# A change to a kernel

A Trainium2 kernel in raw Bass. Each change is traced through the code before it is run; then its result is given, and at the end why.

## The inputs

From the reference program:

~~~python
kernel_name = 'mk_decoder_preln_d1_seqx_r8_217c9c'
~~~

The reference program's inputs, by name, type and shape:

~~~text
x: float32 [64, 128, 128]
ctx_1024: float32 [64, 77, 128]
mask_BxSxS2_if1: int32 [64, 128, 77]
L0_attn_Wq: float32 [128, 128]
L0_attn_Wk: float32 [128, 128]
L0_attn_Wv: float32 [128, 128]
L0_attn_Wff: float32 [128, 128]
L0_attn_bff: float32 [128]
L0_xattn_Wq: float32 [128, 128]
L0_xattn_bq: float32 [128]
L0_xattn_Wk: float32 [128, 128]
L0_xattn_bk: float32 [128]
L0_xattn_Wv: float32 [128, 128]
L0_xattn_bv: float32 [128]
L0_xattn_Wo: float32 [128, 128]
L0_xattn_bo: float32 [128]
L0_ffn_Wp: float32 [128, 128]
L0_ffn_sim_matrix: float32 [8, 128]
L0_ffn_temperature: float32 []
L0_ffn_W1: float32 [8, 128, 512]
L0_ffn_b1: float32 [8, 512]
L0_ffn_W2: float32 [8, 512, 128]
L0_ffn_b2: float32 [8, 128]
~~~

## The kernel

This version passes the check below. Parts that the changes do not touch are left out, as marked.

~~~python
import concourse.bass as bass
from concourse import mybir
from contextlib import ExitStack
from math import exp, prod
F32 = mybir.dt.float32
F32R = mybir.dt.float32r
BF16 = mybir.dt.bfloat16
I32 = mybir.dt.int32
U32 = mybir.dt.uint32
ALU = mybir.AluOpType
ACT = mybir.ActivationFunctionType
AX = mybir.AxisListType
B, S, D = 64, 128, 128
SC = 77
H, DH = 16, 8
E, F = 8, 512
NS = 4
NB = B // NS
T = NS * S
TC = NS * SC
FC = F // 128
NPAIR = 6
KS = NPAIR * DH
NG = 2
HG = H // NG
GP = 64
KM = GP + KS + 3
CS = SC + KS
# ... lines 29 to 34 stand in the diff
LN_EPS = 1e-5
TS = 512
TQ = TS // 128
DW = D + 2
REGION = B * S + TS
NT = 2 * B * S // TS + E - 1
SPARE = E - 1
RP = B * S // 128
# ... lines 43 to 49 left out
UNITS = 4 * NS
LEAD = 1
STEPS = UNITS + LEAD + 2
BANK = {"q": 0, "k": 0, "cq": 1, "ck": 1, "m": 0, "cm": 0}
VW = 32
OW = VW // NG
# ... lines 56 to 60 left out
NY = 4
# ... lines 62 to 64 left out
class Steps:
    def __init__(self, sem, per, base=0):
        self.sem, self.per, self.base = sem, per, base
    def val(self, block, k=None):
        return block * self.per + (self.base + (self.per if k is None else k))
def program(nc, x, ctx_in, mask, Wq, Wk, Wv, Wff, bff, xWq, xbq, xWk, xbk, xWv, xbv, xWo, xbo,
            Wp, WpT, sim, temp, W12, out):
    ctx = ExitStack()
    with ctx:
# ... lines 74 to 80 left out
        def sem(name, per=1):
            return Steps(ctx.enter_context(nc.semaphore(name)), per)
        def dram(name, shape, dt=F32):
            return nc.dram_tensor(name, shape, dt, kind="Internal").ap()
        x_v = x.rearrange("(n s) p d -> n p s d", s=NS)
        ctx_v = ctx_in.rearrange("(n s) p d -> n p s d", s=NS)
        mask_v = mask.rearrange("(n s) k p -> n k s p", s=NS)
# ... lines 88 to 95 stand in the diff
        mhalf, euler = sb("mhalf", [128, NS]), sb("euler", [128, NS])
        iota8 = sb("iota8", [128, E])
        w_q, w_k, w_v, w_ff = (sb(n, [128, 128]) for n in ("w_q", "w_k", "w_v", "w_ff"))
# ... lines 99 to 110 left out
        big = sb("big", [128, 4, NS * H * VW])
        vaug, cvaug = ([big[:, k + i].rearrange("p (q g w) -> p q g w", g=NG, w=VW) for i in range(2)] for k in (0, 2))
        qkbig = sb("qkbig", [128, 4 * HG * T], BF16)
        cbig = sb("cbig", [128, 2 * H * (TC + T)], BF16)
# ... lines 115 to 119 left out
        cin = sa("cin", [SC, NS, D])
        mk = sa("mk", [SC, NS, S], I32)
        mbT = sa("mbT", [SC, T], BF16)
# ... lines 123 to 125 left out
        xnT = {n: sa(f"xnT_{n}", [128, T]) for n in ("1", "2", "3")}
        cT = sa("cT", [128, TC])
# ... lines 128 to 132 left out
        parts = {n: sa(f"parts_{n}", [128, 3, T], BF16) for n in ("q", "k", "cq")}
        parts["ck"] = sa("parts_ck", [128, 3, TC], BF16)
        parts["m"] = parts["cm"] = sa("parts_m", [3 * H, T], BF16)
        place = {n: (2, 1, 0) if n in ("k", "ck") else (0, 1, 2) for n in parts}
        rest = {n: sa(f"rest_{n}", [128, T]) for n in ("q", "k")}
        rest["cq"] = rest["q"]
        rest["ck"] = sa("rest_ck", [128, TC])
        def stacks(tile, at, rows, heads, cols):
            return [tile[0:rows, at + i * heads * cols:at + (i + 1) * heads * cols].rearrange("p (h t) -> p h t", h=heads)
                    for i in range(2)]
        qs, ks = stacks(qkbig, 0, KM, HG, T), stacks(qkbig, 2 * HG * T, KM, HG, T)
        cks, cqs = stacks(cbig, 0, CR, H, TC), stacks(cbig, 2 * H * TC, CR, H, T)
        negm = {n: sa(f"negm_{n}", [128, NS, H]) for n in ("m", "cm")}
        left = sa("left", [128, NS, H])
        third_m = sa("third_m", [128, NS, 3, H], BF16)
        probs = [sa(f"probs{i}", [128, T]) for i in range(4)]
        oT = dict.fromkeys("sc", sa("oT", [128, NO, T]))
        rden = {n: sa(f"rden_{n}", [128, NS, H]) for n in ("s", "c")}
        on = dict.fromkeys("sc", sa("on", [128, NS, H, DH]))
        onT = dict.fromkeys("sc", sa("onT", [128, T]))
# ... lines 153 to 182 left out
        row = [sb(f"row{i}", [128, TQ], I32) for i in range(NY)]
# ... lines 184 to 187 left out
        const_in = sem("const_in")
        ident_ok = sem("ident_ok")
        preset = {n: sem(f"preset_{n}") for n in ("ck", "v", "cv")}
        ones_in = sem("ones_in", 32)
        gate_set, gate_mm, gate_ev = sem("gate_set"), sem("gate_mm"), sem("gate_ev")
# ... lines 193 to 200 left out
        ONE = ("x1T", "x2T", "x3T", "cT", "q", "k", "v", "cq", "ck", "cv", "m", "cm", "onT_s", "onT_c",
               "y_s", "y_c", "pj0", "pj1", "rank")
        filled = {n: sem(f"{n}_filled") for n in ONE}
        drained = {n: sem(f"{n}_drained") for n in ONE}
        for n in ("s", "c"):
            filled[f"oTT_{n}"] = sem(f"oTT_{n}_filled", NO)
            drained[f"oTT_{n}"] = sem(f"oTT_{n}_drained", NO)
        part1 = {n: sem(f"{n}_part1") for n in ("q", "k", "cq", "ck")}
# ... lines 209 to 211 left out
        dumped = {n: sem(f"{n}_dumped", 16) for n in ("q", "k", "cq", "ck")}
        stacked = {n: sem(f"{n}_stacked", 16 * c) for n, c in
                   {"q": NG * len(RUNS), "k": NG * len(RUNS), "cq": NG * len(RUNS), "ck": NG * len(RUNS), "m": NG * 3, "cm": 3}.items()}
        max_f = {n: sem(f"{n}_sc_filled", UNITS) for n in ("m", "cm")}
# ... lines 216 to 231 left out
        wh_ok, wl_ok, vl_ok = follow(part1["q"], 1), follow(drained["q"], 1), sem("vl_ok", 2)
# ... lines 233 to 236 left out
        xT_f, xh_ok, xl_ok = follow(filled["k"], 1), follow(part1["k"], 1), follow(drained["k"], 1)
# ... lines 238 to 240 left out
        filled["xT"], drained["xT"] = xT_f, xl_ok
        filled["back"], drained["back"] = back_f, yo_ok
        y12_in = [follow(s, 32) for s in [x_in, xa_in, c_in, mk_in] + [stacked[n] for n in ("q", "k", "cq", "ck")]]
        first_sum, both_sum = follow(max_ok["m"], 1), follow(max_ok["cm"], 1)
        x3_in, out_st = follow(stacked["m"], 16), sem("out_st", 16)
        CONSTS = [(w_q, Wq), (w_k, Wk), (w_v, Wv), (w_ff, Wff), (cw_q, xWq), (cw_k, xWk), (cw_v, xWv), (cw_o, xWo),
# ... lines 247 to 251 left out
        widths = dict(cnt=E, full=E, tls=E, ends=E, used=E + 1, over=E, pre=E, rest_rows=E, base_i=E, first=1, cum=E * E,
                      more=E * (B * S // TS), past=NT * E, red=NT, iota2=NT, tab_f=2 * NT)
# ... lines 254 to 275 left out
        def on_(b):
            return not isinstance(b, int) or 0 <= b < NB
        def steps(engine, body, after={}):
            for t in range(-3, NB + 2):
                body(t, t % 2)
                if t in after:
                    after[t]()
# ... lines 283 to 285 left out
        def spare_tile(k):
            row = E * REGION + k * TS
            return xs_d[row:row + TS].rearrange("(p c) w -> p c w", c=TQ)
        with nc.Block() as block:
            @block.sync
            def _(sp):
                def constants():
                    for dst, src in CONSTS[::2]:
# ... lines 294 to 300 stand in the diff
                                 ones[0:3, 0:cols].unsqueeze(1).broadcast_to([3, HG * NS, cols])).then_inc(ones_in.sem, 16)
                def stack(n, b, dst):
                    sp.wait_ge(dumped[n].sem, dumped[n].val(b))
                    for g in range(NG):
                        if n == "k" and b < 2:
                            sp.wait_ge(ident_ok.sem, 7)
                            ones_under(n, dst, GP * g + KS, slice(0, HG))
# ... lines 308 to 314 stand in the diff
                    if n == "ck" and b < 2:
                        for g in range(NG):
                            ones_under(n, dst, CS, slice(g * HG, (g + 1) * HG))
# ... lines 318 to 324 stand in the diff
                    sp.wait_ge(drained["m"].sem, drained["m"].val(b))
                    for g in range(NG):
                        for c in range(3):
                            row, head = GP * g + KS + c, H * c + HG * g
                            sp.dma_start(dst[row:row + 1, :, :], parts["m"][head:head + HG, :]).then_inc(stacked["m"].sem, 16)
                def body(t, par):
                    if on_(t - 1):
                        for n, dst in (("ck", cks), ("cq", cqs)):
                            wait_block(sp, st_f["c"], t - 3)
                            stack_cross(n, t - 1, dst[1 - par])
# ... lines 335 to 337 left out
                    if on_(t - 3):
                        sp.wait_ge(drained["y_c"].sem, drained["y_c"].val(t - 3))
# ... lines 340 to 343 left out
                    if on_(t):
                        wait_block(sp, stacked["ck"], t - 1)
                        sp.nop(nofuse=True)
                        dump("ck", t)
                    if on_(t + 3):
                        wait_block(sp, ln_ok["1"], t + 2)
                        sp.dma_start(xin[:], x_v[t + 3]).then_inc(x_in.sem, 16)
                    if on_(t + 2):
                        for n, dst in (("q", qs), ("k", ks)):
# ... lines 353 to 359 stand in the diff
                        sp.dma_start(xagain[:], x_v[t + 1]).then_inc(xa_in.sem, 16)
                    if t == NB - 1:
                        load(0)
                        load(1)
                    if on_(t):
                        dump("cq", t)
# ... lines 366 to 415 left out
                steps(sp, body, {-3: constants, 0: lambda: spares(1, 3), 1: lambda: spares(3, 5),
                                 2: lambda: spares(5, SPARE)})
                for i in range(LATE + 2, NT):
# ... lines 419 to 421 left out
                    if i == 8:
                        sp.wait_ge(drained["y_c"].sem, drained["y_c"].val(NB - 1))
# ... lines 424 to 437 left out
            def _(pool):
# ... lines 439 to 492 left out
                def twin(b, row):
                    pool.wait_ge(ln_ok["3"].sem, ln_ok["3"].val(b))
                    nc.gpsimd.tensor_copy(row[:, :, 1, 0:D], row[:, :, 0, 0:D]).then_inc(twin_ok.sem, 1)
# ... lines 496 to 537 left out
                def body(t, par):
                    if on_(t - 2):
                        shares("cm", t - 2)
                    if on_(t):
                        wait_block(pool, drained["y_s"], t - 1)
# ... lines 543 to 548 left out
                    if on_(t - 1):
                        if t == 1:
                            pool.wait_ge(gate_set.sem, 7)
                        wait_block(pool, drained["y_c"], t - 3)
                        pool.wait_ge(drained["y_s"].sem, drained["y_s"].val(t - 1))
# ... lines 554 to 562 left out
                    if on_(t):
                        third("ck", t)
                    if on_(t + 2):
                        pool.wait_ge(drained["k"].sem, drained["k"].val(t + 2))
                        nc.gpsimd.tensor_copy(parts["k"][:, 1, :], rest["k"][:]).then_inc(part2["k"].sem, 1)
# ... lines 568 to 590 left out
                    if on_(t):
# ... lines 592 to 596 left out
                        third("cq", t)
                def places():
                    for tile in cks:
                        nc.gpsimd.tensor_copy(tile[0:SC].rearrange("p h (s k) -> p (h s) k", k=SC),
                                              identb[0:SC, 0:SC].unsqueeze(1).broadcast_to([SC, H * NS, SC]))\
                            .then_inc(preset["ck"].sem, 1)
                def numbers():
                    pool.wait_ge(const_in.sem, 16 * len(CONSTS))
                    pool.wait_ge(gate_set.sem, 4)
                    nc.gpsimd.tensor_tensor(out=sim_rn[:], in0=sim_ss[:], in1=mhalf[0:E, 0:1], op=ALU.pow)\
                        .then_inc(iotas.sem, 1)
                    nc.gpsimd.iota(iota_r[:], pattern=[[REGION, E]], base=0, channel_multiplier=0,
                                   allow_small_or_imprecise_dtypes=True).then_inc(iotas.sem, 1)
                    nc.gpsimd.iota(iota_k[:], pattern=[[TS, S * B // TS]], base=0, channel_multiplier=0,
# ... lines 611 to 619 stand in the diff
                    nc.gpsimd.memset(empty, 0.0).then_inc(fill_ok.sem, 1)
                    pool.wait_ge(fill_ok.sem, 2)
                    nc.gpsimd.iota(empty[:, :, D].bitcast(I32), pattern=[[1, TQ]], base=2 * B * S, channel_multiplier=TQ)\
                        .then_inc(fill_ok.sem, 1)
                steps(pool, body, {-2: numbers, -1: first_spare})
# ... lines 625 to 649 left out
                    for c in range(TQ):
                        scatter(i, c)
            @block.scalar
# ... lines 653 to 659 stand in the diff
                def first(n, b, bias=None):
                    p = parts[n]
                    act.wait_ge(filled[n].sem, filled[n].val(b))
                    src = wb[BANK[n]][0:p.shape[0], 0:p.shape[2]]
                    if bias is None:
                        i = nc.scalar.activation(p[:, place[n][0], :], src, ACT.Copy)
                    else:
                        i = nc.scalar.activation(p[:, place[n][0], :], src, ACT.Identity, bias=bias[:, 0:1])
                    i.then_inc(part1[n].sem, 1)
                def fold(b, dst):
# ... lines 670 to 675 stand in the diff
                def normalise(n, b, src, s):
                    if s == 0:
                        act.wait_ge(ln_nm[n].sem, ln_nm[n].val(b))
# ... lines 679 to 681 left out
                def attend(n, b, rows, scale, between):
                    for u in range(STEPS):
# ... lines 684 to 692 left out
                        between(u)
# ... lines 694 to 698 left out
                def body(t, par):
                    def in_x(u):
                        if 2 <= u < 2 + NS and on_(t + 2):
                            normalise("1", t + 2, xin, u - 2)
                        if u == 4 and on_(t - 3):
                            evac(onT["c"][:], "onT_c", t - 3, 1)
                        if u == 5 and t >= NB and on_(t - 2):
                            evac(parts["cm"][:], "cm", t - 2, 0, rows=3 * H)
                        if u == (5 if t < NB else 7) and on_(t - 1):
                            if t == 1:
                                act.wait_ge(preset["cv"].sem, 4)
                            act.wait_ge(filled["cv"].sem, filled["cv"].val(t - 1))
                            nc.scalar.activation(in_pair(cvaug[1 - par])[0:SC, :, :, 0:DH],
                                                 wb[0][0:SC, :].rearrange("p (q g i) -> p q g i", g=NG, i=DH),
                                                 ACT.Copy).then_inc(drained["cv"].sem, 1)
                        if u == 7 and t < NB and on_(t - 2):
                            evac(parts["cm"][:], "cm", t - 2, 0, rows=3 * H)
                        if u == (8 if t < NB else 6) and on_(t - 2):
                            fold(t - 2, cqs[par])
                        if u == 8 and on_(t + 2):
# ... lines 719 to 724 stand in the diff
                            wait_block(act, dumped["ck"], t - 1)
                            first("ck", t, bk_c)
                        if u == 12 and on_(t + 2):
                            second("q", t + 2)
                        if u == 13 and on_(t + 2):
                            first("k", t + 2)
                        if u == 13 and on_(t):
                            second("ck", t)
                    def in_y(u):
                        if 0 <= u < 0 + NS and on_(t - 3) and t <= NB:
                            norm3(t - 3, u)
                        if u == 4 and on_(t):
                            evac(onT["s"][:], "onT_s", t, 1)
                        if u == gate_of(t)["turned"] and on_(t - 3):
# ... lines 739 to 744 stand in the diff
                            normalise("2", t, x2, u - 10)
                        if u == 13 and on_(t + 2):
                            if t + 2 == 0:
                                act.wait_ge(preset["v"].sem, 4)
                            act.wait_ge(filled["v"].sem, filled["v"].val(t + 2))
                            nc.scalar.activation(in_pair(vaug[par])[:, :, :, 0:DH],
                                                 wb[0][:].rearrange("p (q g i) -> p q g i", g=NG, i=DH),
                                                 ACT.Copy).then_inc(drained["v"].sem, 1)
# ... lines 753 to 756 left out
                        if u == 17 and on_(t):
                            first("cq", t, bq_c)
# ... lines 759 to 762 left out
                    attend("s", t, 128, float(D) ** -0.5, in_x)
                    if t in BURSTS:
                        burst(*BURSTS[t])
                    attend("c", t - 2, SC, float(DH) ** -0.5, in_y)
                    if on_(t):
                        second("cq", t)
# ... lines 769 to 773 left out
                def squares(b, half):
# ... lines 775 to 782 left out
                    nc.scalar.activation(graw[:, 2 * half:2 * half + 2, :], raw, ACT.Copy)\
                        .then_inc(drained[n].sem, 1)
# ... lines 785 to 810 left out
                def tile(i, before, behind, between=None):
                    act.wait_ge(bias_ok.sem, bias_ok.val(i))
                    for c in range(FC):
# ... lines 814 to 818 left out
                        if c == 0 and behind is not None:
                            split_w(behind)
                        if c == 1 and behind is not None:
                            high(behind)
                        if c == 1 and before is not None:
                            add_b2(before)
                        if between is not None:
                            between(i, c)
# ... lines 827 to 834 left out
                def gate():
# ... lines 836 to 839 left out
                steps(act, body, {-1: gate})
# ... lines 841 to 861 left out
            def _(dve):
                def ones_beside(tiles, n, rows):
                    for tile in tiles:
                        nc.vector.memset(tile, 0.0).then_inc(preset[n].sem, 1)
# ... lines 866 to 875 stand in the diff
                        i = nc.vector.bn_stats(lnst[n][:, s, :], src[:, s, :])
                    i.then_inc(ln_st[n].sem, 1)
                    dve.wait_ge(ln_st[n].sem, ln_st[n].val(b, 1))
# ... lines 879 to 882 left out
                def remainder(n, b, bias=None):
                    p, r = parts[n], rest[n]
                    dve.wait_ge(part1[n].sem, part1[n].val(b))
                    src = wb[BANK[n]][0:p.shape[0], 0:p.shape[2]]
                    if bias is None:
                        i = nc.vector.tensor_tensor(out=r[:], in0=src, in1=p[:, place[n][0], :], op=ALU.subtract)
                    else:
                        i = nc.vector.scalar_tensor_tensor(out=r[:], in0=src, scalar=bias[:, 0:1], in1=p[:, place[n][0], :],
                                                           op0=ALU.add, op1=ALU.subtract)
                    i.then_inc(drained[n].sem, 1)
                def maxima(n, b, cols, between):
                    for u in range(STEPS):
                        if on_(b) and u < UNITS:
                            s, half, g = u // 4, u // 2 % 2, u % 2
                            dve.wait_ge(max_f[n].sem, max_f[n].val(b, u + 1))
# ... lines 898 to 904 stand in the diff
                    v = wb[out_bank(b, k)][:].rearrange("p (h w) -> p h w", w=OW)
                    r = rden[n][:, half].rearrange("p s h -> p (s h)")
                    nc.vector.reciprocal(r, v[:, :, DH]).then_inc(rden_ok[n].sem, 1)
                    dve.wait_ge(rden_ok[n].sem, rden_ok[n].val(b, k + 1))
                    nc.vector.tensor_tensor(out=on[n][:, half].rearrange("p s h i -> p (s h) i"), in0=v[:, :, 0:DH],
                                            in1=r.unsqueeze(2).broadcast_to([128, 2 * H, DH]),
                                            op=ALU.mult).then_inc(drained[key].sem, 1)
                def add_residual(n, b, res, dst):
# ... lines 913 to 916 left out
                    nc.vector.tensor_tensor(out=dst[:], in0=wb[1][:].rearrange("p (s d) -> p s d", s=NS), in1=res[:],
                                            op=ALU.add).then_inc(drained[k].sem, 1)
                    dve.wait_ge(drained[k].sem, drained[k].val(b))
                def choose(b):
                    dve.wait_ge(drained["pj0"].sem, drained["pj0"].val(b))
                    dve.wait_ge(drained["pj1"].sem, drained["pj1"].val(b))
# ... lines 923 to 937 left out
                def mark(b):
# ... lines 939 to 941 left out
                    nc.vector.tensor_tensor(out=eq[:].rearrange("p s k e -> p (s k) e"),
                                            in0=iota8[:].unsqueeze(1).broadcast_to([128, 2 * NS, E]),
# ... lines 944 to 959 left out
                def route(b):
# ... lines 961 to 966 left out
                    nc.vector.tensor_tensor(out=base[:], in0=base[:], in1=bank[:, NS * E:(NS + 1) * E], op=ALU.add)\
                        .then_inc(drained["rank"].sem, 1)
# ... lines 969 to 977 left out
                def masks(b, dst, k):
# ... lines 979 to 983 left out
                    nc.vector.tensor_copy(dst[0:SC, k * n:(k + 1) * n, :], mbT[:].unsqueeze(1).broadcast_to([SC, n, T]))\
                        .then_inc(mask_ok.sem, 1)
                def body(t, par):
                    def in_x(u):
                        if u < NO and on_(t - 3):
                            divide("c", t - 3, u)
                        if u in MASKS and on_(t - 1):
                            masks(t - 1, cqs[1 - par], MASKS.index(u))
                        if u == 6 and on_(t - 3):
                            wait_block(dve, x3_st, t - 4)
                            add_residual("c", t - 3, x2res[1 - par], x3)
                        if u == 7 and on_(t - 3):
                            stats("3", t - 3, x3)
                        if u == 11 and on_(t + 2):
                            wait_block(dve, part3["cq"], t - 1)
                            remainder("q", t + 2)
                        if u == 12 and on_(t):
                            wait_block(dve, part3["ck"], t - 1)
                            remainder("ck", t, bk_c)
                        if u == 14 and on_(t + 2):
                            wait_block(dve, part3["k"], t + 1)
                            remainder("k", t + 2)
                    def in_y(u):
# ... lines 1007 to 1024 left out
                        if u == 18 and on_(t):
                            wait_block(dve, part3["q"], t + 2)
                            remainder("cq", t, bq_c)
# ... lines 1028 to 1039 left out
                    def in_x_too(u):
                        in_x(u)
                        if t - 3 == EARLY_BLOCKS and 0 < u < 10:
# ... lines 1043 to 1049 stand in the diff
                def low(i):
                    dve.wait_ge(xh_ok.sem, xh_ok.val(i))
                    nc.vector.tensor_tensor(out=xl[i % 2], in0=x_bank[:], in1=hi32(xh[i % 2]), op=ALU.subtract)\
# ... lines 1053 to 1069 left out
                def split_both(i):
                    if i == 0:
                        dve.wait_ge(dumped["cq"].sem, dumped["cq"].val(NB - 1))
# ... lines 1073 to 1085 left out
                def result(i):
# ... lines 1087 to 1090 left out
                    nc.vector.tensor_copy(row[k][:], number[par][:]).then_inc(yo_ok.sem, 1)
# ... lines 1092 to 1095 left out
                def tile(i, before, behind, between=None):
                    if between is not None:
                        between(i, -1)
                    low_g(i, 0)
                    if behind is not None:
                        split_w(behind)
                    if between is not None:
                        between(i, 0)
                    low_g(i, 1)
                    if behind is not None:
                        low(behind)
                    if between is not None:
                        between(i, 1)
# ... lines 1109 to 1153 left out
                def tiles_needed(out, at_least):
                    def steps_of():
                        step(nc.vector.tensor_tensor(out=more, in0=cnt.unsqueeze(2).broadcast_to([128, E, S * B // TS]),
                                                     in1=iota_k[:].unsqueeze(1).broadcast_to([128, E, S * B // TS]), op=ALU.is_gt))
# ... lines 1158 to 1160 left out
                def early_counts():
                    step(nc.vector.scalar_tensor_tensor(out=cnt, in0=base[:], scalar=float(1 - TS), in1=iota_r[:],
                                                        op0=ALU.add, op1=ALU.subtract))
                def early_rest():
                    step(nc.vector.tensor_scalar(rest_rows, full, -float(TS), float(REGION), ALU.mult, ALU.add))
                def early_rows():
                    step(nc.vector.scalar_tensor_tensor(out=tab_f[:, 1, 0:EARLY], in0=iota_t[:, 0:EARLY], scalar=float(TS),
# ... lines 1168 to 1170 left out
                def early_left_too():
                    step(nc.vector.tensor_scalar(over, over, float(EARLY), 0.0, ALU.add, ALU.max))
                def early_used():
                    step(nc.vector.tensor_tensor(out=used[:, 0:E], in0=over, in1=full, op=ALU.min))
                def late_pre():
                    step(nc.vector.tensor_scalar(pre, used[:, 1:E + 1], float(TS), float(REGION), ALU.mult, ALU.add))
                def late_first():
                    step(nc.vector.tensor_scalar(first_row, used[:, 0:1], float(TS), None, ALU.mult))
                def late_iota():
                    step(nc.vector.tensor_scalar(iota2[:, 0:NT - EARLY], iota_t[:, 0:NT - EARLY], float(TS), first_row[:, 0:1],
# ... lines 1181 to 1193 left out
                def gate():
                    dve.wait_ge(const_in.sem, 16 * len(CONSTS))
                    nc.vector.reciprocal(itemp[:], temp_b[:]).then_inc(gate_set.sem, 1)
                    dve.wait_ge(gate_set.sem, 2)
                    nc.vector.tensor_tensor_reduce(out=sim_u[:], in0=sim_n[:], in1=sim_n[:], scale=1.0, scalar=0.0,
                                                   op0=ALU.mult, op1=ALU.add, accum_out=sim_sq_sum[:]).then_inc(gate_set.sem, 1)
                    dve.wait_ge(gate_set.sem, 3)
                    nc.vector.tensor_scalar(sim_ss[:], sim_sq_sum[:], L2_EPS2, None, ALU.max).then_inc(gate_set.sem, 1)
                    dve.wait_ge(iotas.sem, 2)
                    nc.vector.tensor_scalar(sim_u[:], sim_n[:], sim_rn[:, 0:1], None, ALU.mult).then_inc(gate_set.sem, 1)
                    nc.vector.tensor_copy(bv_x, bv_c[:, 0:1].broadcast_to([128, 128])).then_inc(gate_set.sem, 1)
                def output_bias():
                    dve.wait_ge(gate_mm.sem, 3)
                    nc.vector.tensor_tensor(out=bo_b[:], in0=bo_b[:], in1=wb[0][:, 0:D], op=ALU.add).then_inc(gate_set.sem, 1)
# ... lines 1208 to 1214 stand in the diff
                def late_counts():
                    step(nc.vector.tensor_tensor(out=cnt, in0=base[:], in1=iota_r[:], op=ALU.subtract))
                def late_tiles():
                    step(nc.vector.tensor_tensor(out=full, in0=tls, in1=used[:, 0:E], op=ALU.subtract))
                def late_rest():
                    step(nc.vector.scalar_tensor_tensor(out=rest_rows, in0=tls, scalar=-float(TS), in1=pre,
# ... lines 1221 to 1226 left out
                def last_block(i, c):
# ... lines 1228 to 1243 left out
                    if i == 10 and c >= 0:
                        if c == 0:
                            dve.wait_ge(drained["rank"].sem, drained["rank"].val(b))
# ... lines 1247 to 1254 left out
                for m in range(MC):
# ... lines 1256 to 1258 left out
                        .then_inc(first_sum.sem, 1)
                    dve.wait_ge(first_sum.sem, first_sum.val(m))
                    nc.vector.tensor_tensor(out=x3a[:, c, :], in0=y1a[:, c, :], in1=y2a[:, c, :], op=ALU.add)\
# ... lines 1262 to 1268 stand in the diff
                    if user[bank] is not None:
                        last, value = user[bank]
                        pe.wait_ge(drained[last].sem, value)
                    user[bank] = (n, drained[n].val(b, k))
# ... lines 1273 to 1278 left out
                def product(n, b, lhsT, rhs, cols):
                    claim(BANK[n], n, b)
                    nc.tensor.matmul(wb[BANK[n]][:, 0:cols], lhsT, rhs, start=True, stop=True).then_inc(filled[n].sem, 1)
# ... lines 1282 to 1287 left out
                def operands(n, half, g, shift):
                    if n in ("m", "s"):
                        return slice(GP * g, GP * g + KS + 3 * shift), 4 * half
                    return slice(0, CR if shift else CS), HG * g + 4 * half
                def scores(n, b, u, qst, kst, cols):
# ... lines 1293 to 1296 left out
                    for j in range(4):
                        i = nc.tensor.matmul(sc_m[u % 2][:, j * cols:(j + 1) * cols], qst[rows, slot + j, s * S:(s + 1) * S],
                                             kst[rows, slot + j, s * cols:(s + 1) * cols], start=True, stop=True)
                    i.then_inc(max_f[n].sem, 1)
                def shifted(n, b, u, qst, kst, cols):
# ... lines 1302 to 1305 left out
                    for j in range(4):
                        i = nc.tensor.matmul(sc_a[u % 2][0:cols, j * S:(j + 1) * S],
                                             kst[rows, slot + j, s * cols:(s + 1) * cols], qst[rows, slot + j, s * S:(s + 1) * S],
                                             start=True, stop=True)
                    i.then_inc(st_f[n].sem, 1)
                def values(n, b, u, va, last):
# ... lines 1312 to 1316 left out
                    for c in range(4):
                        i = nc.tensor.matmul(pv[s // 2][VW * c:VW * (c + 1), slot * S:(slot + 1) * S],
                                             va[:, HG * s + 4 * half + c, g, :],
                                             probs[u % 4][:, c * S:(c + 1) * S], start=(g == 0), stop=(g == 1))
                    i.then_inc(pv_ok[n].sem, 1)
                def beside(attn, maxi, between):
                    for u in range(STEPS):
                        if maxi and u < UNITS:
                            scores(maxi[0], maxi[1], u, *maxi[2:])
                        if attn:
                            n, b, qst, kst, va, cols, last = attn
                            if LEAD <= u < UNITS + LEAD:
                                shifted(n, b, u - LEAD, qst, kst, cols)
# ... lines 1330 to 1336 stand in the diff
                    for s in range(NS):
                        i = nc.tensor.matmul(wb[BANK[n]][0:3 * H, s * S:(s + 1) * S],
                                             third_m[:, s].rearrange("p c h -> p (c h)"), identb[:], start=True, stop=True)
                    i.then_inc(filled[n].sem, 1)
                def outputs_T(n, b, k):
# ... lines 1342 to 1345 left out
                    for slot in range(4):
                        i = nc.tensor.transpose(wb[bank][:, slot * S:(slot + 1) * S],
                                                oT[n][:, k, slot * S:(slot + 1) * S], ident[:])
                    i.then_inc(filled[key].sem, 1)
                def divided_T(n, b):
                    pe.wait_ge(drained[f"oTT_{n}"].sem, drained[f"oTT_{n}"].val(b))
                    transposes(f"onT_{n}", b, 1, [on[n][:, s].rearrange("p h i -> p (h i)") for s in range(NS)], 128)
                def project(n, b, w):
                    pe.wait_ge(drained[f"onT_{n}"].sem, drained[f"onT_{n}"].val(b))
                    by_token(f"y_{n}", b, 1, onT[n], w[:], D, S)
                def body(t, par):
                    def in_x(u):
                        if u < NO and on_(t - 3):
                            outputs_T("c", t - 3, u)
                        if u == 3 and on_(t - 3):
                            divided_T("c", t - 3)
                        if u == 4 and t >= NB and on_(t - 2):
                            maxima_T("cm", t - 2)
                        if u == (4 if t < NB else 6) and on_(t - 1):
                            by_token("cv", t - 1, 0, cT, cw_v[:], D, SC)
                        if u == 5 and on_(t - 3):
                            project("c", t - 3, cw_o)
                        if u == 6 and t < NB and on_(t - 2):
                            maxima_T("cm", t - 2)
                        if u == 8 and on_(t + 2):
                            pe.wait_ge(ln_ok["1"].sem, ln_ok["1"].val(t + 2))
                            transposes("x1T", t + 2, 0, [xn["1"][:, s, :] for s in range(NS)], 128)
                        if u == 9 and on_(t):
                            pe.wait_ge(c_in.sem, c_in.val(t))
# ... lines 1375 to 1380 stand in the diff
                            product("ck", t, cw_k[:], cT[:], TC)
                        if u == 13 and on_(t + 2):
                            product("k", t + 2, w_k[:], xnT["1"][:], T)
                    def in_y(u):
# ... lines 1385 to 1396 left out
                        if u == 12 and on_(t + 2):
                            by_token("v", t + 2, 0, xnT["1"], w_v[:], D, S)
# ... lines 1399 to 1403 left out
                        if u == 16 and on_(t):
                            pe.wait_ge(drained["x2T"].sem, drained["x2T"].val(t))
                            product("cq", t, cw_q[:], xnT["2"][:], T)
                        if t in OPENED and u == OPENED[t][1]:
                            front(OPENED[t][0])
                        if t == NB + 1 and u == 16:
# ... lines 1410 to 1415 stand in the diff
                        pe.wait_ge(drained["v"].sem, drained["v"].val(t))
                        pe.wait_ge(stacked["m"].sem, stacked["m"].val(t))
                        attn = ("s", t, qs[par], ks[par], vaug[par], S, ("c", t - 3))
                    if on_(t + 1):
                        for n in ("q", "k"):
                            pe.wait_ge(stacked[n].sem, stacked[n].val(t + 1))
# ... lines 1422 to 1428 stand in the diff
                        pe.wait_ge(oT_ok["c"].sem, oT_ok["c"].val(t - 3))
                        burst(*BURSTS[t])
                        pe.wait_ge(g_ok.sem, g_ok.val(BURSTS[t][1] - 1))
                    attn = maxi = None
                    wait_block(pe, max_ok["m"], t + 1)
                    if on_(t - 2):
                        pe.wait_ge(drained["cv"].sem, drained["cv"].val(t - 2))
                        pe.wait_ge(stacked["cm"].sem, stacked["cm"].val(t - 2))
                        attn = ("c", t - 2, cqs[par], cks[par], cvaug[par], SC, ("s", t))
                    if on_(t - 1):
                        for n in ("cq", "ck"):
                            pe.wait_ge(stacked[n].sem, stacked[n].val(t - 1))
                        if isinstance(t, int) and t - 1 < 2:
                            pe.wait_ge(ones_in.sem, ones_in.val(2 + t - 1))
                            pe.wait_ge(preset["ck"].sem, t)
                        pe.wait_ge(mask_ok.sem, mask_ok.val(t - 1))
                        maxi = ("cm", t - 1, cqs[1 - par], cks[1 - par], SC)
                    beside(attn, maxi, in_y)
                def gate():
                    pe.wait_ge(drained[user[0][0]].sem, user[0][1])
                    pe.wait_ge(gate_set.sem, 5)
# ... lines 1450 to 1453 left out
                    pe.wait_ge(gate_set.sem, 6)
                    nc.tensor.matmul(wb[0][:, 0:D], bv_x, cw_o[:], start=True, stop=True).then_inc(gate_mm.sem, 1)
                    pe.wait_ge(gate_set.sem, 7)
# ... lines 1457 to 1459 left out
                def gate_scores(b, half):
                    n = f"pj{half}"
                    pe.wait_ge(drained["x3T"].sem, drained["x3T"].val(b))
                    claim(half, n, b)
                    for k in range(2):
                        s = 2 * half + k
                        i = nc.tensor.matmul(wb[half][:, (D + E) * k:(D + E) * (k + 1)], xnT["3"][:, s * S:(s + 1) * S],
# ... lines 1467 to 1611 left out
~~~

## The check

Each version is built for the chip and then run in the instruction-level simulator with its race detector on. The run must end, and the outputs must be finite and agree with the reference within bounds. A version can fail by a data race, a semaphore race, a deadlock, NaN or inf, wrong values, a read of memory that it has not written, or a refusal by the build. The simulator fills memory that was never written with NaN and refuses most reads of bytes that still belong to an earlier tile.

## Change 1, to the kernel above

~~~diff
--- before.py
+++ after.py
@@ -29,6 +29,7 @@
 CR = CS + 3
 WROW = FC * D + F + 8
 NW = 3
+PAD = 32
 MASKS = (4, 5, 9, 13)
 RUNS = ((0, 0), (3, 1), (5, 2))
 MASKED = -(2.0 ** 100)
@@ -88,8 +89,8 @@
         x3_d = dram("x3_d", [B * S, D])
         y12_d = dram("y12_d", [2 * B * S + TS, D])
         x3_v = x3_d.rearrange("(n s p) d -> n p s d", s=NS, p=S)
-        stk = {"q": dram("stk_q", [3, D, T], BF16), "k": dram("stk_k", [3, D, T], BF16),
-               "cq": dram("stk_cq", [3, D, T], BF16), "ck": dram("stk_ck", [3, D, TC], BF16)}
+        stk = {n: [dram(f"stk_{n}{i}", [3, D, cols + PAD], BF16)[:, :, 0:cols] for i in range(2)]
+               for n, cols in (("q", T), ("k", T), ("cq", T), ("ck", TC))}
         xs_d = dram("xs_d", [SLOTS, DW])
         ident = sb("ident", [128, 128])
         identb = sb("identb", [128, 128], BF16)
@@ -294,7 +295,7 @@
                         sp.dma_start(dst[:], src).then_inc(const_in.sem, 16)
                 def dump(n, b):
                     sp.wait_ge(part3[n].sem, part3[n].val(b))
-                    sp.dma_start(stk[n].rearrange("c r t -> r c t"), parts[n][:]).then_inc(dumped[n].sem, 16)
+                    sp.dma_start(stk[n][b % 2].rearrange("c r t -> r c t"), parts[n][:]).then_inc(dumped[n].sem, 16)
                 def ones_under(n, dst, row, heads):
                     cols = dst.shape[2] // NS
                     sp.dma_start(dst[row:row + 3, heads, :].rearrange("c j (s k) -> c (j s) k", k=cols),
@@ -308,7 +309,7 @@
                         for place, skip in RUNS:
                             left = 3 - skip
                             some = slice(0, left) if n == "q" else slice(skip, 3)
-                            row, view = GP * g + DH * place, stk[n][some].rearrange("c (i g j) t -> g (c i) j t", i=DH, g=NG)
+                            row, view = GP * g + DH * place, stk[n][b % 2][some].rearrange("c (i g j) t -> g (c i) j t", i=DH, g=NG)
                             sp.dma_start(dst[row:row + DH * left, :, :], view[g]).then_inc(stacked[n].sem, 16)
                 def stack_cross(n, b, dst):
                     sp.wait_ge(dumped[n].sem, dumped[n].val(b))
@@ -318,7 +319,7 @@
                     for place, skip in RUNS:
                         left = 3 - skip
                         some = slice(0, left) if n == "cq" else slice(skip, 3)
-                        row, view = SC + DH * place, stk[n][some].rearrange("c (i g j) t -> g (c i) j t", i=DH, g=NG)
+                        row, view = SC + DH * place, stk[n][b % 2][some].rearrange("c (i g j) t -> g (c i) j t", i=DH, g=NG)
                         for g in range(NG):
                             sp.dma_start(dst[row:row + DH * left, g * HG:(g + 1) * HG, :], view[g]).then_inc(stacked[n].sem, 16)
                 def fold(b, dst):
@@ -353,7 +354,8 @@
                             wait_block(sp, st_f["s"], t)
                             stack(n, t + 2, dst[par])
                     if on_(t + 1):
-                        fold(t + 1, qs[1 - par])
+                        if t + 1 >= 2:
+                            fold(t + 1, qs[1 - par])
                         wait_block(sp, filled["cT"], t)
                         sp.dma_start(cin[:], ctx_v[t + 1]).then_inc(c_in.sem, 16)
                         wait_block(sp, xres_ok, t)
@@ -611,9 +613,9 @@
                                    allow_small_or_imprecise_dtypes=True).then_inc(iotas.sem, 1)
                     nc.gpsimd.iota(iota_t[:], pattern=[[1, NT]], base=0, channel_multiplier=0,
                                    allow_small_or_imprecise_dtypes=True).then_inc(iotas.sem, 1)
+                def first_spare():
                     pool.wait_ge(ident_ok.sem, 9)
                     places()
-                def first_spare():
                     pool.dma_start(spare_tile(0), fill).then_inc(listed[1].sem, 16)
                 def empty_tile():
                     pool.wait_ge(drained["oTT_c"].sem, drained["oTT_c"].val(NB - 1))
@@ -653,7 +655,6 @@
             def _(act):
                 for dst, src in CONSTS[1::2]:
                     act.dma_start(dst[:], src).then_inc(const_in.sem, 16)
-                act.wait_ge(const_in.sem, 16 * len(CONSTS))
                 def evac(dst, n, b, bank, cols=T, rows=128):
                     act.wait_ge(filled[n].sem, filled[n].val(b))
                     nc.scalar.activation(dst, wb[bank][0:rows, 0:cols], ACT.Copy).then_inc(drained[n].sem, 1)
@@ -670,6 +671,12 @@
                     act.wait_ge(drained["cm"].sem, drained["cm"].val(b))
                     for c in range(3):
                         act.dma_start(dst[CS + c:CS + c + 1, :, :], parts["cm"][H * c:H * (c + 1), :]).then_inc(stacked["cm"].sem, 16)
+                def first_folds(b, dst):
+                    act.wait_ge(drained["m"].sem, drained["m"].val(b))
+                    for g in range(NG):
+                        for c in range(3):
+                            row, head = GP * g + KS + c, H * c + HG * g
+                            act.dma_start(dst[row:row + 1, :, :], parts["m"][head:head + HG, :]).then_inc(stacked["m"].sem, 16)
                 def second(n, b):
                     act.wait_ge(drained[n].sem, drained[n].val(b))
                     nc.scalar.activation(parts[n][:, 1, :], rest[n][:], ACT.Copy).then_inc(part2[n].sem, 1)
@@ -719,6 +726,8 @@
                             evac(xnT["1"][:], "x1T", t + 2, 0)
                         if u == 9 and on_(t):
                             evac(cT[:], "cT", t, 1, TC)
+                        if u == 10 and t == -2:
+                            act.wait_ge(const_in.sem, 16 * len(CONSTS))
                         if u == 10 and on_(t + 2):
                             first("q", t + 2)
                         if u == 11 and on_(t):
@@ -739,6 +748,8 @@
                             turned(t - 3)
                         if u == 7 and on_(t + 1):
                             evac(parts["m"][:], "m", t + 1, 0, rows=3 * H)
+                        if u == 8 and on_(t + 1) and t + 1 < 2:
+                            first_folds(t + 1, qs[1 - par])
                         if u in gate_of(t)["squares"] and on_(t - 3):
                             squares(t - 3, gate_of(t)["squares"].index(u))
                         if 10 <= u < 10 + NS and on_(t):
@@ -866,10 +877,11 @@
                     dve.wait_ge(preset[n].sem, 2)
                     for tile in tiles:
                         nc.vector.memset(in_pair(tile)[0:rows, :, :, DH:DH + 1], 1.0).then_inc(preset[n].sem, 1)
-                ones_beside(vaug, "v", 128)
-                for e in range(E):
-                    i = nc.vector.memset(iota8[:, e:e + 1], float(e))
-                i.then_inc(gate_set.sem, 1)
+                def beside_first():
+                    ones_beside(vaug, "v", 128)
+                    for e in range(E):
+                        i = nc.vector.memset(iota8[:, e:e + 1], float(e))
+                    i.then_inc(gate_set.sem, 1)
                 def stats(n, b, src):
                     wait_block(dve, ln_nm[n], b - 1)
                     for s in range(NS):
@@ -898,7 +910,8 @@
                             nc.vector.tensor_reduce(out=negm[n][:, s, HG * g + 4 * half:HG * g + 4 * half + 4],
                                                     in_=sc_m[u % 2][:, 0:4 * cols].rearrange("p (j k) -> p j k", j=4),
                                                     op=ALU.max, axis=AX.X, negate=True).then_inc(max_ok[n].sem, 1)
-                        between(u)
+                        if between is not None:
+                            between(u)
                 def divide(n, b, k):
                     key, half = f"oTT_{n}", slice(2 * k, 2 * k + 2)
                     dve.wait_ge(filled[key].sem, filled[key].val(b, k + 1))
@@ -1043,7 +1056,10 @@
                             early_table(u)
                         if u == 2 and t in BURSTS:
                             split_both(BURSTS[t][0])
-                    maxima("m", t + 1, S, in_x_too)
+                    if t == -1:
+                        for u in range(STEPS):
+                            in_x(u)
+                    maxima("m", t + 1, S, in_x_too if t != -1 else None)
                     if t in BURSTS:
                         burst(*BURSTS[t])
                     maxima("cm", t - 1, SC, in_y)
@@ -1208,7 +1224,7 @@
                 def beside_and_bias():
                     ones_beside(cvaug, "cv", SC)
                     output_bias()
-                steps(dve, body, {-2: gate, -1: beside_and_bias})
+                steps(dve, body, {-3: beside_first, -2: gate, -1: beside_and_bias})
                 def late_base():
                     stepped()
                     nc.vector.tensor_copy(base_i, base[:]).then_inc(base_seen.sem, 1)
@@ -1262,7 +1278,6 @@
                         .then_inc(both_sum.sem, 1)
             @block.tensor
             def _(pe):
-                pe.wait_ge(const_in.sem, 16 * len(CONSTS))
                 pe.wait_ge(ident_ok.sem, 11)
                 user = [None, None]
                 def claim(bank, n, b, k=None):
@@ -1330,7 +1345,8 @@
                             if u >= LEAD + 2 and u % 2 == 0:
                                 values(n, b, u - LEAD - 3, va, last)
                                 values(n, b, u - LEAD - 2, va, last)
-                        between(u)
+                        if between is not None:
+                            between(u)
                 def maxima_T(n, b):
                     claim(BANK[n], n, b)
                     pe.wait_ge(split[n].sem, split[n].val(b))
@@ -1375,6 +1391,8 @@
                             transposes("cT", t, 1, [cin[:, s, :] for s in range(NS)], 128)
                         if u == 10 and on_(t + 2):
                             pe.wait_ge(drained["x1T"].sem, drained["x1T"].val(t + 2))
+                            if t == -2:
+                                pe.wait_ge(const_in.sem, 16 * len(CONSTS))
                             product("q", t + 2, w_q[:], xnT["1"][:], T)
                         if u == 11 and on_(t):
                             pe.wait_ge(drained["cT"].sem, drained["cT"].val(t))
@@ -1410,6 +1428,9 @@
                             outputs_T("c", NB - 1, 0)
                         if u == 2 and t in BURSTS:
                             back(BURSTS[t][1] - 1)
+                    if t == -1:
+                        for u in range(STEPS):
+                            in_x(u)
                     attn = maxi = None
                     wait_block(pe, max_ok["cm"], t - 2)
                     if on_(t):
@@ -1422,7 +1443,7 @@
                         if isinstance(t, int) and t + 1 < 2:
                             pe.wait_ge(ones_in.sem, ones_in.val(t + 1))
                         maxi = ("m", t + 1, qs[1 - par], ks[1 - par], S)
-                    beside(attn, maxi, in_x)
+                    beside(attn, maxi, in_x if t != -1 else None)
                     if t in BURSTS:
                         pe.wait_ge(max_ok["cm"].sem, max_ok["cm"].val(t - 2))
                         pe.wait_ge(exp_ok["c"].sem, exp_ok["c"].val(t - 3))
~~~

### Trace

1. The hunks, in order.
- Constants: `PAD = 32`.
- `stk`: each name becomes two padded DRAM tensors, sliced back to `cols`.
- `dump`, `stack` and `stack_cross` index `stk[n][b % 2]`.
- sync body: `fold(t + 1, ...)` only for `t + 1 >= 2`.
- gpsimd: the `ident_ok` wait and `places()` move from `numbers` (after step -2) to `first_spare` (after step -1).
- scalar: the opening `const_in` wait moves to `u == 10 and t == -2`. `first_folds` is added and called at `u == 8` of `in_y` for blocks 0 and 1.
- vector: the `vaug` presets and `iota8` move to `beside_first` after step -3. `between` may be None. At t = -1 all of `in_x` runs before `maxima("m", 0)`.
- tensor: the opening `const_in` wait moves to before `product("q", 0)`. At t = -1 all of `in_x` runs before the waits for `maxi` and before `beside`.

2. Is the padded slice still a legal source? For q it is [3, 128, 512] with row pitch 544. `"c (i g j) t -> g (c i) j t"` splits the row dimension and joins c with i. The c step is 128 rows and i runs 8 values of step 16 rows, so the join is uniform: 8 × 16 = 128 rows, pad included. The inner run stays contiguous, and the pad is neither written nor read. Writer and reader of block b both use `b % 2`. This closes.

3. Do the moved folds count correctly? Each block still gives NG·3 = 6 DMAs of 16 on `stacked["m"]`, which is 96, the value of `per`. `row` = 48..50 and 112..114. The stack runs cover 0..23, 24..39 and 40..47 in each group, so they are disjoint. At t = -1, par = 1 and the target is `qs[0]`, which attention at t = 0 reads as `qs[par]`.
Can block 1's increments meet the wait for block 0? `first_folds(1)` at t = 0 stands after `attend("s", 0)`. That consumes scores issued by the tensor engine after `pe.wait_ge(stacked["m"].sem, stacked["m"].val(t))`. So block 0 is complete first. Block 2's fold on sync waits `drained["m"].val(2)`, produced at t = 1 after `attend("s", 1)`, so the same chain holds. Overwriting `parts["m"]` with blocks 1 and 2 is ordered by that chain too.

4. Does removing fold from sync at t = -1 and 0 expose `cin` or `xagain`? At t = -1 both loads are the first of their buffer. At t = 0 `wait_block(sp, filled["cT"], t)` and the `xres_ok` wait still stand before them. This closes.

5. Constants. The scalar engine at t = -2 does `normalise` and `evac x1T`, then waits at u = 10. The biases `bk_c` and `bq_c` appear at t = 0. The tensor engine uses `ident` at u = 8, covered by `ident_ok` 11, and `w_q` at u = 10 after its new wait; `w_k` and `w_v` follow later. The vector engine's `gate` waits for itself after step -2, before the bias remainders. This closes.

6. `beside_first` after step -3 keeps its `gate_set` increment ahead of `gate`'s, since both are in vector program order. The scalar engine waits `preset["v"]` 4 before block 0's `vaug` write at t = -2, u = 13. There is no cycle: step -3's vector work needs nothing from it in the printed lines.

7. `places()` after gpsimd step -1: `cks` rows 0..76. The tensor engine waits `preset["ck"]` 1 at t = 1 and 2 at t = 2. `stack_cross` starts at row SC = 77. No overlap.

8. The reordered t = -1. Tensor `in_x(-1)` has block 1 active (`on_(t + 2)`): `transposes("x1T", 1)`, `product("q", 1)`, `product("k", 1)`. These use `wb` banks, while the scores use `sc_m`, so the order of `claim` is the same. Could it hang? The scalar engine's `in_x` at t = -1 has no active attention and follows freely, and the vector engine now runs `remainder` first as well. No cycle appears.

9. What kept block 1 from overwriting `parts["q"]` while block 0 was being dumped? There is one `parts["q"]` tile. Its reader is `sp.dma_start(stk[n][b % 2]..., parts[n][:]).then_inc(dumped[n].sem, 16)`. Its next writer is `first("q", 1)` at scalar step -1, u = 10, whose only printed wait is `filled["q"].val(1)`. Before the change, `product("q", 1)` was issued inside `beside(attn, maxi, in_x)` after `pe.wait_ge(stacked[n].sem, stacked[n].val(t + 1))`, here `stacked["q"].val(0)`. The stack DMAs wait for `dumped["q"].val(0)`, so filled q(1) implied that the dump had finished reading.
Now, at t = -1, `for u in range(STEPS): in_x(u)` stands above that wait, so `filled["q"]` reaches 2 without it.

10. Is there another path to `dumped["q"].val(0)`? Inputs of `product("q", 1)`: `drained["x1T"]` for block 1, and the bank's earlier user through `claim`. x1T(1) needs `ln_ok["1"]` for block 1, from `xin` block 1, loaded by sync at t = -2 after `wait_block(sp, ln_ok["1"], t + 2)`, i.e. block 0. That load precedes `stack(n, t + 2, ...)`, the first printed place where sync waits for `dumped`. So even if the q dump was issued before the load, no wait for `dumped` is in the chain. The Trainium skill's DMA page states that completion is not FIFO per issuing engine and that the ordering an author has is the full completion semaphore. The double `stk` separates the DRAM side only; the SBUF tile `parts["q"]` stays single.

11. Cross-check with ck. Its product also runs in `in_x` ahead of the tensor engine's wait for the previous block's stack, and there the code has `wait_block(act, dumped["ck"], t - 1)` before `first("ck", t, bk_c)`. The branches for q and k show no such wait: `first("q", t + 2)` and `first("k", t + 2)` stand directly under their conditions. So q and k have no wait for `dumped` of their own, and k(1) stands against the dump of k(0) in the same way.

12. Later trips: at t = 0 `in_x` runs again inside `beside`, after the wait for `stacked["q"].val(1)`, so q(2) is ordered. Only at t = -1 does `in_x` run ahead of that wait. `rest["q"]` has a similar question: `wait_block(dve, part3["cq"], t - 1)` is empty at t = -1, and the former `maxima("m", 0)` wait no longer precedes `remainder("q", 1)`. Whether part3 of q(0) precedes it depends on left-out lines, so it is not decided.

13. Weighing. Copies, folds, constants and presets hold. The fault met first is scalar `first("q", 1)` writing `parts["q"][:, 0, :]`, with nothing printed ordering it behind the dump DMA of block 0 that reads it; k follows. Left-out scalar lines could hold a wait, but the printed branches do not. Timing may leave the values right, yet the race detector looks for order. The forecast is a data race.

Verdict before the run: it fails with a data race (chance of passing: 24 in 100).

### Result

The version failed with a semaphore race.

~~~text
SemaphoreRace: SP (I-123) increments semaphore 189:q_stacked from 96 to 112 and is not ordered after PE (I-12642)'s wait for it >= 96, which can be met by SP (I-99) (incremented it to 16), SP (I-100) (incremented it to 32), SP (I-101) (incremented it to 48), SP (I-102) (incremented it to 64), SP (I-103) (incremented it to 80), SP (I-104) (incremented it to 96) and also by SP (I-100) (incremented it to 32), SP (I-101) (incremented it to 48), SP (I-102) (incremented it to 64), SP (I-103) (incremented it to 80), SP (I-104) (incremented it to 96) and this update: on hardware the wait may pass after either.
~~~

## Trying a fix

The message says that SP's first `stack("q", 1)` increment, 96 to 112, can stand in for block 0's counted increments in PE's wait for 96. The change put `in_x(-1)` before that wait, so `product("q", 1)`, its dump and its stack no longer follow it. SP's `st_f["s"]` wait is empty at t = -1. A repair can order block 1's increments after block 0's six; waiting in `stack` does so and keeps the early products. The same loss affects `stacked["k"]` and `ones_in`: `ones_under` for k(1) can increment beyond 32 before PE's wait is ordered. Steps 9 and 11 also ask about the order before `first("q", 1)` and `first("k", 1)`; waits for `dumped` state it directly.

~~~diff
--- before.py
+++ after.py
@@ -302,4 +302,7 @@
                                  ones[0:3, 0:cols].unsqueeze(1).broadcast_to([3, HG * NS, cols])).then_inc(ones_in.sem, 16)
                 def stack(n, b, dst):
+                    wait_block(sp, stacked[n], b - 1)
+                    if n == "k" and b == 1:
+                        sp.wait_ge(ones_in.sem, ones_in.val(b - 1))
                     sp.wait_ge(dumped[n].sem, dumped[n].val(b))
                     for g in range(NG):
@@ -730,4 +733,5 @@
                             act.wait_ge(const_in.sem, 16 * len(CONSTS))
                         if u == 10 and on_(t + 2):
+                            wait_block(act, dumped["q"], t + 1)
                             first("q", t + 2)
                         if u == 11 and on_(t):
@@ -737,4 +741,5 @@
                             second("q", t + 2)
                         if u == 13 and on_(t + 2):
+                            wait_block(act, dumped["k"], t + 1)
                             first("k", t + 2)
                         if u == 13 and on_(t):
~~~

SP now issues block 1's stacks only after all 96 increments of block 0 have landed, and the k ones only after 32, so PE's waits cannot be met by later updates. The dump waits protect `parts` and, through `part1`, also `rest["q"]`. The old order already implied these completions, so a new deadlock is unlikely. The risk is another semaphore or buffer in left-out lines that relied on PE's former order at t = -1. Chance of passing: 77 in 100.

The patched version passed the check.

The run confirms that the patched version passes; it was not run on a chip. The SP wait on `stacked[n]` cures the reported fault and keeps the early products. The waits on `ones_in` and `dumped` were not tested alone. That the `st_f["s"]` wait "is empty at t = -1", and that the new `wait_block` calls wait for the block they name, rests on the left-out `wait_block`.

## Why change 1 failed

The message's rule decides the case: an increment that a wait did not count is safe when it is ordered after the wait, or after the increments that the wait counted. The Trainium skill's DMA page gives the basis: two DMAs in flight on one semaphore can satisfy a wait before the earlier one has landed. Before the change, `product("q", 1)` stood inside `beside` after the wait, so the data chain ordered the increment.

Whether a chip is exposed too is left open here. No version was run on a chip.

The trace in hindsight. Step 9 found the removed order ("`filled["q"]` reaches 2 without it") but followed it only to the tile `parts["q"]`, never to the semaphore whose wait had been bypassed. Step 3 asked exactly the right question for `stacked["m"]`, "Can block 1's increments meet the wait for block 0?", and no step asked it for q and k. Step 8 tested the reordering only for the order of `claim` and for a hang.

From steps 9 to 11, step 13 forecast a data race on `parts["q"]` and k as "The fault met first". That forecast is false: the failing run reported a semaphore race instead. The patched version adds waits on `dumped` before both writes. But the failing run had executed `first("q", 1)` before the reported increment, whose `stack` waits for `dumped["q"].val(1)`, and it reported no data race there; so that pair was ordered.

To carry over. When a producer is moved ahead of a wait on a counting semaphore, check that the next block's increments of that same semaphore are still ordered after the wait or after the increments that the wait counts, and that the accesses to its buffers are still ordered.
